# A change to a kernel

A Trainium2 kernel in raw Bass for eight cores. Each change is traced through the code before it is run; then its result is given, and at the end why.

## The inputs

From the reference program:

~~~python
kernel_name = 'mk_prb_d1_jaxref_1024_f3efc2'
def setup_inputs(seed: int = 0):
    np.random.seed(seed)
    _w = jnp.asarray
    def _L0_attn_setup():
        import jax, jax.numpy as jnp
        import numpy as np
        NUM_HEADS = 16
        DIM = 1024
        HARMONICS = 32
        B, L = (2, 2048)
        def holo_linear(x, basis, phase, amp):
            resonance = jnp.einsum('bli,hi->blh', x, basis)
            w = amp * jnp.cos(phase)
            return jnp.einsum('blh,oh->blo', resonance, w)
        key = jax.random.key(seed)
        ks = jax.random.split(key, 13)
        two_pi = 2.0 * np.pi
        def make_proj(k0, k1):
            basis = jax.random.normal(k0, (HARMONICS, DIM), dtype=jnp.float32)
            basis = basis / jnp.linalg.norm(basis, axis=1, keepdims=True)
            phase = jax.random.normal(k1, (DIM, HARMONICS), dtype=jnp.float32) * two_pi
            amp = jnp.ones((DIM, HARMONICS), dtype=jnp.float32) / HARMONICS
            return (basis, phase, amp)
        x = jax.random.normal(ks[0], (B, L, DIM), dtype=jnp.float32)
        bq, pq, aq = make_proj(ks[1], ks[2])
        bk, pk, ak = make_proj(ks[3], ks[4])
        bv, pv, av = make_proj(ks[5], ks[6])
        bo, po, ao = make_proj(ks[7], ks[8])
        return {'x': x, 'basis_q': bq, 'phase_q': pq, 'amp_q': aq, 'basis_k': bk, 'phase_k': pk, 'amp_k': ak, 'basis_v': bv, 'phase_v': pv, 'amp_v': av, 'basis_o': bo, 'phase_o': po, 'amp_o': ao}
    _L0_attn_in = _L0_attn_setup()
    def _L0_ffn_setup():
        import jax, jax.numpy as jnp
        import numpy as np
        B, S, D = (1, 2048, 1024)
        E, K, F = (8, 2, 1408)
        NS = 2
        SCALE = 2.5
        def _swiglu_mlp(x, wg, wu, wd):
            return jax.nn.silu(x @ wg) * (x @ wu) @ wd
        key = jax.random.key(seed)
        ks = jax.random.split(key, 8)
        s = 0.02
        return {'hidden_states': jax.random.normal(ks[0], (B, S, D), jnp.float32), 'gate_w': jax.random.normal(ks[1], (E, D), jnp.float32) * s, 'w_gate': jax.random.normal(ks[2], (E, D, F), jnp.float32) * s, 'w_up': jax.random.normal(ks[3], (E, D, F), jnp.float32) * s, 'w_down': jax.random.normal(ks[4], (E, F, D), jnp.float32) * s, 'sw_gate': jax.random.normal(ks[5], (D, F * NS), jnp.float32) * s, 'sw_up': jax.random.normal(ks[6], (D, F * NS), jnp.float32) * s, 'sw_down': jax.random.normal(ks[7], (F * NS, D), jnp.float32) * s}
    _L0_ffn_in = _L0_ffn_setup()
    _d = {
        "L0_attn_x": _L0_attn_in["x"],
        "L0_attn_basis_q": _L0_attn_in["basis_q"],
        "L0_attn_phase_q": _L0_attn_in["phase_q"],
        "L0_attn_amp_q": _L0_attn_in["amp_q"],
        "L0_attn_basis_k": _L0_attn_in["basis_k"],
        "L0_attn_phase_k": _L0_attn_in["phase_k"],
        "L0_attn_amp_k": _L0_attn_in["amp_k"],
        "L0_attn_basis_v": _L0_attn_in["basis_v"],
        "L0_attn_phase_v": _L0_attn_in["phase_v"],
        "L0_attn_amp_v": _L0_attn_in["amp_v"],
        "L0_attn_basis_o": _L0_attn_in["basis_o"],
        "L0_attn_phase_o": _L0_attn_in["phase_o"],
        "L0_attn_amp_o": _L0_attn_in["amp_o"],
        "L0_ffn_gate_w": _L0_ffn_in["gate_w"],
        "L0_ffn_w_gate": _L0_ffn_in["w_gate"],
        "L0_ffn_w_up": _L0_ffn_in["w_up"],
        "L0_ffn_w_down": _L0_ffn_in["w_down"],
        "L0_ffn_sw_gate": _L0_ffn_in["sw_gate"],
        "L0_ffn_sw_up": _L0_ffn_in["sw_up"],
        "L0_ffn_sw_down": _L0_ffn_in["sw_down"],
    }
    _x0 = _d["L0_attn_x"]
    _d["L0_attn_x"] = jax.random.normal(jax.random.fold_in(jax.random.key(seed), 1), (8, 2048, 1024), dtype=_x0.dtype)
    del _x0
    return _d
~~~

## The kernel

This version passes the check below. Parts that the changes do not touch are left out, as marked.

~~~python
import numpy as np
from contextlib import ExitStack
import concourse.bass as bass
import concourse.mybir as mybir
from concourse.bass_utils import run_bass_kernel_spmd
F32 = mybir.dt.float32
BF16 = mybir.dt.bfloat16
I32 = mybir.dt.int32
AF = mybir.ActivationFunctionType
ALU = mybir.AluOpType
AX = mybir.AxisListType.X
T = 2048
D = 1024
NC8 = 8
NT = 16
NTG = 4
NHEAD = 16
HARM = 32
E = 8
NFM = 11
NMOE = E * NFM
NFS = 22
NHID = NMOE + NFS
GSZ = 4
BIG = 100.0
EPS_LN = 1e-5
TWO_PI = 6.283185307179586
HALF_PI = 1.5707963267948966
INV_2PI = 1.0 / TWO_PI
PI_LO = 3.1415925
FBLK = ((0, 512), (512, 512), (1024, 384))
MT = NT
NEAR = 5
WPIECES = ((0, 1), (2, 3), (4,), (5,))
NG = NHEAD // 4
STEPS = [(qb, g, kc, pr) for qb in range(NTG) for g in range(NG)
         for kc in range(NT) for pr in range(2)]
NSTEP = len(STEPS)
NUNIT = NFS * NTG
FILL0, FILL1 = 2, 500
RK_UNIT = 4
WDA = 8
def blocks_done(s):
    return max(0, min(4 * NUNIT, (s + 1 - FILL0) * 4 * NUNIT // (FILL1 - FILL0)))
def step_of(q):
    return min(s for s in range(NSTEP) if blocks_done(s) > q)
def units_at(s, part):
    return [q // 4 for q in range(blocks_done(s - 1), blocks_done(s)) if q % 4 == part]
C_BQ, C_BK, C_BV, C_BO, C_GW, C_PH, C_AM, NPAR = 0, 256, 512, 768, 1024, 1088, 2112, 3136
SEM_NAMES = (
    "g_iota", "d_par", "v_self", "v_const", "v_cwred", "a_sin", "v_params", "v_w",
    "t_m", "v_m", "dx0", "dx1", "dx2", "dx3", "v_bn", "a_sd", "v_nb", "a_xn", "v_xnh", "g_xnl",
    "dxn0", "dxn1",
    "t_th", "t_tl", "a_fm", "a_xl", "t_g8", "v_lg", "t_k", "v_k", "t_rq", "a_rq",
    "t_qp", "a_qp", "v_cm", "t_cm", "v_mval", "t_bb", "v_bias",
    "v_sub", "a_exps", "v_comb", "v_mask", "t_rk", "v_rk", "v_addr", "v_nt", "d_ls", "d_list", "v_idx",
    "t_st", "a_exp", "t_pv", "v_pv", "v_rn", "t_ro", "a_ro",
    "dws0", "dws1", "dwd", "t_xg", "a_th", "v_h", "t_xu", "v_gl",
    "dxa", "dxb", "t_dn", "v_o", "doa", "dob",
# ... lines 60 to 63 left out
def build_nc():
    nc = bass.Bass("TRN2", target_bir_lowering=False)
    x_h = nc.dram_tensor("x", [T, D], F32, kind="ExternalInput")
    par_h = nc.dram_tensor("par", [128, NPAR], F32, kind="ExternalInput")
    w_gate_h = nc.dram_tensor("w_gate", [E, D, 1408], F32, kind="ExternalInput")
    w_up_h = nc.dram_tensor("w_up", [E, D, 1408], F32, kind="ExternalInput")
    w_down_h = nc.dram_tensor("w_down", [E, 1408, D], F32, kind="ExternalInput")
    sw_gate_h = nc.dram_tensor("sw_gate", [D, 2816], F32, kind="ExternalInput")
    sw_up_h = nc.dram_tensor("sw_up", [D, 2816], F32, kind="ExternalInput")
    sw_down_h = nc.dram_tensor("sw_down", [2816, D], F32, kind="ExternalInput")
    out_h = nc.dram_tensor("out", [T, D], F32, kind="ExternalOutput")
    xn_d = nc.dram_tensor("xn_d", [T, D], BF16, kind="Internal")
    list_d = nc.dram_tensor("list_d", [128 * 128, 2], F32, kind="Internal")
    def sb(name, shape, dtype, stack, side=None):
        if side is None:
            return stack.enter_context(nc.sbuf_tensor(name, shape, dtype))
        return stack.enter_context(nc.sbuf_tensor(name, shape, dtype, side=side))
    def pt(name, shape, dtype, stack):
        return stack.enter_context(nc.psum_tensor(name, shape, dtype))
# ... lines 83 to 87 left out
    bias128 = sb("bias128", [128, 1], F32, so)
    triu = sb("triu", [128, 128], BF16, so)
    ones_sq = sb("ones_sq", [128, 128], BF16, so)
# ... lines 91 to 148 left out
    st1p = ExitStack()
    p_th = [pt(f"p_th{b}", [128, 1024], BF16, st1p) for b in range(2)]
    p_tl = [pt(f"p_tl{b}", [128, 1024], BF16, st1p) for b in range(2)]
    p_q = [pt(f"p_q{b}", [128, 512], F32, st1p) for b in range(2)]
    p_g8 = [pt(f"p_g8{b}", [128, 512], F32, st1p) for b in range(2)]
    st1p.close()
    st1.close()
# ... lines 156 to 159 left out
    xnh_fm = sb("xnh_fm", [128, NC8 * T], BF16, st_x)
    st_x.close()
    wd_b = sb("wd_b", [128, (NFS - WDA) * D], BF16, st_g)
    sb("wd_rest", [128, NC8 * T - (NFS - WDA) * D], BF16, st_g)
    st_w = ExitStack()
    ws_g = [sb(f"ws_g{b}", [128, NC8 * 256], BF16, st_w) for b in range(2)]
    ws_u = [sb(f"ws_u{b}", [128, NC8 * 256], BF16, st_w) for b in range(2)]
    st_a = ExitStack()
    qp = sb("qp", [128, NG * T], BF16, st_a)
    resk4 = sb("resk4", [128, T], BF16, st_a)
    resv = sb("resv", [128, NT * HARM], BF16, st_a)
    gt4 = sb("gt4", [128, NG * 128], BF16, st_a)
    p_sb = [sb(f"p_sb{b}", [128, 1024], BF16, st_a) for b in range(4)]
    r_sb = sb("r_sb", [128, 512], F32, st_a)
    z_sb = sb("z_sb", [128, 512], F32, st_a)
    rz = sb("rz", [128, 512], F32, st_a)
    th = [sb(f"th{b}", [128, 512], F32, st_a) for b in range(2)]
    hg = [sb(f"hg{b}", [128, 512], F32, st_a) for b in range(2)]
    st2p = ExitStack()
    p_s = [pt(f"p_s{b}", [128, 1024], F32, st2p) for b in range(2)]
    p_pv = [pt(f"p_pv{b}", [128, 512], F32, st2p) for b in range(2)]
    p_f = [pt(f"p_f{b}", [128, 512], F32, st2p) for b in range(2)]
    st2p.close()
    st_a.close()
    st_w.close()
    st4 = ExitStack()
    x4 = [sb(f"x4_{b}", [128, D], F32, st4) for b in range(2)]
    o4 = [sb(f"o4_{b}", [128, D], F32, st4) for b in range(2)]
    st4p = ExitStack()
    p_o = [pt(f"p_o{b}", [128, 1024], F32, st4p) for b in range(2)]
    st4p.close()
    st4.close()
# ... lines 192 to 217 left out
    def v3(th):
        return th.ap().rearrange("p (i e) -> p i e", e=8)
    def b3(th16):
        return bass.AP(th16, 0, [[16, 128], [1, 16], [0, 8]])
    def fm(th, c, tg):
        return th[:, c * T + tg * 512: c * T + tg * 512 + 512]
    def expert_tiles(eng, e, count, tile, rest):
        def at(mark):
            return f"{eng.engine.name}_e{e}_{mark}"
# ... lines 227 to 255 left out
    def far_tail(eng, far):
        done = f"{eng.engine.name}_end"
        eng.br(done)
        for far_tiles in far:
            far_tiles()
        nc.switch_bb(done)
    def tile_counts(eng):
        regs = [eng.alloc_register(f"nt{e}_{eng.engine.name}") for e in range(E)]
        for e in range(E):
            eng.reg_load(regs[e], ntile[0:1, e:e + 1])
        return regs
    def slot_col(th, e, t, w=1):
        return th[:, (e * MT + t) * w:(e * MT + t + 1) * w]
    def weight_piece(e, j):
        b = e % 2
        if j < 4:
            dst, src = (weg[b], w_gate_h) if j < 2 else (weu[b], w_up_h)
            c0 = (j % 2) * 4
            return (dst.ap()[:, c0 * 1408:(c0 + 4) * 1408].rearrange("p (c f) -> p c f", c=4),
                    src[e, c0 * 128:(c0 + 4) * 128, :].rearrange("(c p) f -> p c f", p=128))
        f0, f1 = (0, 6) if j == 4 else (6, NFM)
        return (wed[b].ap()[:, f0 * D:f1 * D].rearrange("p (c f) -> p c f", c=f1 - f0),
                w_down_h[e, f0 * 128:f1 * 128, :].rearrange("(c p) f -> p c f", p=128))
    def wd_chunk(f):
        return (wd_a, f * D) if f < WDA else (wd_b, (f - WDA) * D)
    def tensor_program(te, S):
# ... lines 282 to 315 left out
        def project_k(tg):
            if tg >= 1:
                te.wait_ge(S["a_qp"], 4 * tg - 1)
            for c in range(NC8):
                mm = te.matmul(p_q[0][:, :], bask4[:, c * 128:(c + 1) * 128], fm(xnh_fm, c, tg),
                               start=(c == 0), stop=(c == NC8 - 1))
            mm.then_inc(S["t_k"], 1)
# ... lines 323 to 338 left out
        for i in range(NT):
# ... lines 340 to 354 left out
            if i >= 1:
                logits_and_v(i - 1)
            if i >= 4 and i % 4 == 0:
                project_k(i // 4 - 1)
            if i == 6:
                head_matrices()
            if i >= 7 and i % 4 == 3:
                project_q((i - 7) // 4)
        logits_and_v(NT - 1)
        project_k(NTG - 1)
        project_q(NTG - 1)
        te.wait_ge(S["v_cm"], 1)
        te.wait_ge(S["v_lg"], NT)
        for k in range(2):
            mm = te.transpose(p_g8[0][0:1, k * 128:(k + 1) * 128], cm2[:, k:k + 1], ident_f[:])
        mm.then_inc(S["t_cm"], 1)
        te.wait_ge(S["v_mval"], 1)
        te.matmul(p_g8[0][:, 256:257], onesrow[:], mval[:],
                  start=True, stop=True).then_inc(S["t_bb"], 1)
        te.wait_ge(S["v_bias"], 1)
        te.wait_ge(S["a_qp"], NG * NTG)
        def scores(s):
            qb, g, kc, pr = STEPS[s]
            if s >= 2:
                te.wait_ge(S["a_exp"], s - 1)
            for j in range(2):
                r0 = 32 * (2 * pr + j)
                mm = te.matmul(p_s[pr][:, j * 512:(j + 1) * 512],
                               resk4[r0:r0 + 32, kc * 128:(kc + 1) * 128],
                               qp[r0:r0 + 32, g * T + qb * 512:g * T + qb * 512 + 512],
                               start=True, stop=True)
            mm.then_inc(S["t_st"], 1)
        def weighted_values(s):
            qb, g, kc, pr = STEPS[s]
            te.wait_ge(S["a_exp"], s + 1)
            if kc == 0 and s >= 32:
                te.wait_ge(S["v_pv"], 4 * (s // 32 - 1) + 2 * pr + 2)
            for j in range(2):
                q = 64 * pr + 32 * j
                te.matmul(p_pv[pr][q:q + 32, :], resv[:, kc * HARM:(kc + 1) * HARM],
                          p_sb[s % 4][:, j * 512:(j + 1) * 512],
                          start=(kc == 0), stop=(kc == NT - 1))
            for j in range(2):
                q = 64 - 64 * pr + 32 * j
                mm = te.matmul(p_pv[pr][q:q + 32, :], ones_sq[:, 0:32],
                               p_sb[s % 4][:, j * 512:(j + 1) * 512],
                               start=(kc == 0), stop=(kc == NT - 1))
            mm.then_inc(S["t_pv"], 1)
        def gate_up_block(q):
            m, part = q // 4, q % 4
            f, tg = m // NTG, m % NTG
            b, f0 = (f // 2) % 2, (f % 2) * 128
            if part == 0:
                if m % 8 == 0:
                    te.wait_ge(S[f"dws{b}"], 32 * (f // 4 + 1))
                if m >= 1:
                    te.wait_ge(S["v_h"], m)
                if m == RK_UNIT:
                    te.wait_ge(S["v_mask"], 1)
                    te.matmul(p_f[0][:, 0:128], triu[:], msk[:], start=True, stop=False)
                    te.matmul(p_f[0][:, 0:128], ones_sq[:], cum2[:, 0:128],
                              start=False, stop=True)
                    te.matmul(p_f[0][:, 128:136], ones_sq[:], cum2[:, 128:136],
                              start=True, stop=True).then_inc(S["t_rk"], 1)
                    te.wait_ge(S["v_rk"], 1)
            elif part == 2 and m >= 1:
                te.wait_ge(S["v_gl"], m)
            ws = ws_g if part < 2 else ws_u
            for c in range(4 * (part % 2), 4 * (part % 2) + 4):
                mm = te.matmul(p_f[part // 2][:, :],
                               ws[b][:, c * 256 + f0:c * 256 + f0 + 128], fm(xnh_fm, c, tg),
                               start=(c == 0), stop=(c == NC8 - 1))
            if part == 1:
                mm.then_inc(S["t_xg"], 1)
            elif part == 3:
                mm.then_inc(S["t_xu"], 1)
        for s in range(NSTEP + 2):
            if s < NSTEP:
                scores(s)
            if s >= 2:
                weighted_values(s - 2)
            for q in range(blocks_done(s - 1), blocks_done(s)):
                gate_up_block(q)
        for tg in range(NTG):
            if tg == 0:
                te.wait_ge(S["v_pv"], 4 * NTG * NG)
            else:
                te.wait_ge(S["a_ro"], tg)
            te.wait_ge(S["v_rn"], NG * (tg + 1))
            for g in range(NG):
                mm = te.matmul(p_pv[0][:, :], gt4[:, g * 128:(g + 1) * 128],
                               qp[:, g * T + tg * 512:g * T + tg * 512 + 512],
                               start=(g == 0), stop=(g == NG - 1))
            mm.then_inc(S["t_ro"], 1)
        te.wait_ge(S["dwd"], 16)
        for i in range(NT):
            if i >= 2:
                te.wait_ge(S["v_o"], i - 1)
            for f in range(NFS):
                if i == 0 and f == WDA:
                    te.wait_ge(S["dwd"], 48)
                wd, off = wd_chunk(f)
                for half in range(2):
                    te.matmul(p_o[i % 2][:, half * 512:half * 512 + 512],
                              g_all[:, (i * NFS + f) * 128:(i * NFS + f + 1) * 128],
                              wd[:, off + half * 512:off + half * 512 + 512],
                              start=(f == 0), stop=False)
            if i % 4 == 0:
                te.wait_ge(S["a_ro"], i // 4 + 1)
            for half in range(2):
                mm = te.matmul(p_o[i % 2][:, half * 512:half * 512 + 512],
                               reso4[:, i * 128:(i + 1) * 128],
                               w_bd[:, half * 512:half * 512 + 512], start=False, stop=True)
            mm.then_inc(S["t_dn"], 1)
        counts = tile_counts(te)
        te.wait_ge(S["v_o"], NT)
        def x_transposes(bank, src, done):
            for c in range(NC8):
                mm = te.transpose(bank[:, c * 128:(c + 1) * 128], src[:, c * 128:(c + 1) * 128],
                                  ident_bf[:])
            mm.then_inc(done, 1)
# ... lines 476 to 478 left out
        for e in range(E):
            b = e % 2
            k0 = e * MT
            def tile(t, e=e, k0=k0, b=b):
# ... lines 483 to 490 left out
                def gate_up(blk):
                    n = 3 * k + blk
                    f0, fn = FBLK[blk]
                    if n >= 2:
                        te.wait_ge(S["a_si"], max(n - 1, 3 * k0))
                    for c in range(NC8):
                        mm = te.matmul(p_g[n % 2][:, 0:fn], xT[:, c * 128:(c + 1) * 128],
# ... lines 498 to 500 left out
                    if n >= 2:
                        te.wait_ge(S["v_g"], max(n - 1, 3 * k0))
                    if t == 0 and blk == 0:
                        te.wait_ge(S[f"dwu{b}"], 32 * (e // 2 + 1))
# ... lines 505 to 508 left out
                    mm.then_inc(S["t_u"], 1)
                def g_transposes(blk, bank):
                    te.wait_ge(S["v_g"], 3 * k + blk + 1)
                    f0, fn = FBLK[blk]
                    for q in range(fn // 128):
                        mm = te.transpose(bank[:, q * 128:(q + 1) * 128],
                                          g_tm[k % 2][:, f0 + q * 128:f0 + (q + 1) * 128],
                                          ident_bf[:])
                    mm.then_inc(S["t_gt"], 1)
                def down(lo, hi):
                    for f in range(lo, hi):
                        for half in range(2):
                            mm = te.matmul(p_y[half][:, :], gT[k % 2][:, f * 128:(f + 1) * 128],
                                           wed[b][:, f * D + half * 512:f * D + half * 512 + 512],
                                           start=(f == 0), stop=(f == NFM - 1))
                            if f == NFM - 1:
                                mm.then_inc(S["t_y"], 1)
# ... lines 526 to 529 left out
                if t >= 1:
                    te.wait_ge(S["a_x0"], min(e + 2, E))
                g_transposes(0, p_gt)
                gate_up(2)
# ... lines 534 to 558 left out
            def rest(n, e=e, k0=k0):
                te.wait_ge(S["t_y"], 2 * (k0 + n))
                if n < MT:
                    te.sem_inc(S["t_g"], 3 * (MT - n))
                    te.sem_inc(S["t_u"], 3 * (MT - n))
                    te.sem_inc(S["t_gt"], 3 * (MT - n))
                    te.sem_inc(S["t_y"], 2 * (MT - n))
                if n < MT - 1:
                    te.sem_inc(S["t_x1"], MT - 1 - n)
            far.append(expert_tiles(te, e, counts[e], tile, rest))
        far_tail(te, far)
    def vector_program(v, S):
        own = 0
        def chain(inst):
            nonlocal own
            own += 1
            inst.then_inc(S["v_self"], 1)
# ... lines 576 to 580 left out
        v.tensor_single_scalar(triu[:], iota2d[:], 0.0, ALU.is_gt)
        v.memset(ones_sq[:], 1.0).then_inc(S["v_const"], 1)
        def stats(i):
            b = i % 2
            v.wait_ge(S[f"dx{i % 4}"], 16 * (i // 4 + 1))
            chain(v.bn_stats(bst[b][:, 0:6], x_tm[i % 4][:, 0:512]))
            chain(v.bn_stats(bst[b][:, 6:12], x_tm[i % 4][:, 512:1024]))
            v.wait_ge(S["v_self"], own)
            v.bn_aggr(mv[b][:], bst[b][:]).then_inc(S["v_bn"], 1)
        def rstd_nbias(i):
            b = i % 2
            v.wait_ge(S["a_sd"], i + 1)
            if i >= 2:
                v.wait_ge(S["a_xn"], i - 1)
            chain(v.reciprocal(rstd[b][:], std[b][:]))
            v.wait_ge(S["v_self"], own)
            v.tensor_scalar(nbias[b][:], mv[b][:, 0:1], rstd[b][:], -1.0, ALU.mult,
                            ALU.mult).then_inc(S["v_nb"], 1)
        P = par[:, C_PH:C_PH + 1024]
        def cos_turns():
            v.wait_ge(S["d_par"], 16)
            chain(v.tensor_scalar(cw_t[:], P, HALF_PI, INV_2PI, ALU.add, ALU.mult))
            v.wait_ge(S["v_self"], own)
            chain(v.tensor_copy(cw_k[:], cw_t[:]))
            v.wait_ge(S["v_self"], own)
            chain(v.tensor_copy(cw_f[:], cw_k[:]))
            chain(v.tensor_single_scalar(cw_t[:], P, HALF_PI, ALU.add))
        def cos_reduce():
            v.wait_ge(S["v_self"], own)
            chain(v.scalar_tensor_tensor(cw_t[:], cw_f[:], -TWO_PI, cw_t[:], ALU.mult, ALU.add))
            v.wait_ge(S["v_self"], own)
            chain(v.tensor_single_scalar(cw_f[:], cw_t[:], PI_LO, ALU.is_gt))
            v.wait_ge(S["v_self"], own)
            chain(v.scalar_tensor_tensor(cw_t[:], cw_f[:], -TWO_PI, cw_t[:], ALU.mult, ALU.add))
        def cos_clamp():
            v.wait_ge(S["v_self"], own)
            chain(v.tensor_single_scalar(cw_f[:], cw_t[:], -PI_LO, ALU.is_lt))
            v.wait_ge(S["v_self"], own)
            chain(v.scalar_tensor_tensor(cw_t[:], cw_f[:], TWO_PI, cw_t[:], ALU.mult, ALU.add))
            v.wait_ge(S["v_self"], own)
            v.tensor_scalar(cw_t[:], cw_t[:], PI_LO, -PI_LO, ALU.min,
                            ALU.max).then_inc(S["v_cwred"], 1)
        def cos_weights():
            v.wait_ge(S["a_sin"], 1)
            v.tensor_tensor(w_bf[:], cw_f[:], par[:, C_AM:C_AM + 1024],
                            ALU.mult).then_inc(S["v_w"], 1)
        def col(c0, n):
            return par[:, c0:c0 + NC8 * n].rearrange("p (c h) -> p c h", c=NC8)
        rhs_v = rhs48.ap().rearrange("p (c h) -> p c h", c=NC8)
        def bases():
# ... lines 631 to 641 left out
            v.tensor_copy(rhs_v[:, :, 8:16],
                          gwd.ap().rearrange("p (c h) -> p c h", c=NC8)).then_inc(S["v_params"], 1)
        def matrices_out():
            v.wait_ge(S["t_m"], 2)
            v.tensor_copy(w_am[:], p_q[0][0:32, :]).then_inc(S["v_m"], 1)
            v.tensor_copy(gt4[:], p_q[1][:, :]).then_inc(S["v_m"], 1)
        def logits_out(i):
            v.wait_ge(S["t_g8"], i + 1)
            v.tensor_reduce(lg_all[:, i * 8:(i + 1) * 8],
                            bass.AP(p_g8[i % 2], 0, [[512, 128], [1, 8], [8, 2]]), AX, ALU.add)
            v.tensor_copy(resv[:, i * HARM:(i + 1) * HARM],
                          p_g8[i % 2][:, 16:48]).then_inc(S["v_lg"], 1)
        def keys_out(tg):
            v.wait_ge(S["t_k"], tg + 1)
            v.tensor_copy(resk4[:, tg * 512:(tg + 1) * 512], p_q[0][:, :]).then_inc(S["v_k"], 1)
            v.wait_ge(S["v_k"], tg + 1)
            chain(v.tensor_reduce(colmax[:, 16 + tg:17 + tg], resk4[:, tg * 512:(tg + 1) * 512],
                                  AX, ALU.max, apply_absolute_value=True))
        def query_max(tg):
            for g in range(NG):
                v.wait_ge(S["a_qp"], 4 * tg + g + 1)
                chain(v.tensor_reduce(colmax[:, 4 * tg + g:4 * tg + g + 1],
                                      qp[:, g * T + tg * 512:g * T + tg * 512 + 512],
                                      AX, ALU.max, apply_absolute_value=True))
# ... lines 666 to 704 left out
        chain(v.tensor_reduce(cm2[:, 0:1], colmax[:, 0:16], AX, ALU.max))
        v.tensor_reduce(cm2[:, 1:2], colmax[:, 16:20], AX, ALU.max).then_inc(S["v_cm"], 1)
        v.wait_ge(S["t_cm"], 1)
        chain(v.tensor_reduce(mrow[:, 0:2], p_g8[0][0:1, 0:256].rearrange("p (k t) -> p k t", k=2),
# ... lines 709 to 719 left out
        def route_shift():
            v.wait_ge(S["v_lg"], NT)
            chain(v.tensor_reduce(m16[:], v3(lg_all), AX, ALU.max))
            v.wait_ge(S["v_self"], own)
            v.tensor_tensor(v3(s_all), v3(lg_all), b3(m16), ALU.subtract).then_inc(S["v_sub"], 1)
# ... lines 725 to 762 left out
        def route_counts():
            chain(v.memset(cum2[:, 0:8], 0.0))
            v.wait_ge(S["v_self"], own)
            chain(v.tensor_copy(cum[:, 8:136], msk[:]))
            chain(v.tensor_copy(cum2[:, 8:16], msk[:, 0:8]))
            v.wait_ge(S["v_self"], own)
            chain(v.tensor_tensor(cum2[:, 16:136], cum[:, 16:136], cum[:, 8:128], ALU.add))
            v.wait_ge(S["v_self"], own)
            chain(v.tensor_copy(cum[:, 8:24], cum2[:, 8:24]))
            chain(v.tensor_tensor(cum[:, 24:136], cum2[:, 24:136], cum2[:, 8:120], ALU.add))
            v.wait_ge(S["v_self"], own)
            chain(v.tensor_copy(cum2[:, 8:40], cum[:, 8:40]))
            chain(v.tensor_tensor(cum2[:, 40:136], cum[:, 40:136], cum[:, 8:104], ALU.add))
            v.wait_ge(S["v_self"], own)
            chain(v.tensor_copy(cum[:, 8:72], cum2[:, 8:72]))
            chain(v.tensor_tensor(cum[:, 72:136], cum2[:, 72:136], cum2[:, 8:72], ALU.add))
            v.wait_ge(S["v_self"], own)
            v.tensor_copy(cum2[:, 8:136], cum[:, 8:136]).then_inc(S["v_mask"], 1)
        def route_weights():
            v.wait_ge(S["v_self"], own)
            chain(v.tensor_tensor(rw16[:], m16[:], m2_16[:], ALU.add))
            v.wait_ge(S["v_self"], own)
            chain(v.tensor_single_scalar(rw16[:], rw16[:], 1e-20, ALU.add))
            v.wait_ge(S["v_self"], own)
            chain(v.reciprocal(rw16[:], rw16[:]))
            v.wait_ge(S["v_self"], own)
            chain(v.tensor_single_scalar(rw16[:], rw16[:], 2.5, ALU.mult))
            chain(v.tensor_tensor(v3(mk1), v3(mk1), b3(m16), ALU.mult))
            chain(v.tensor_tensor(v3(mk2), v3(mk2), b3(m2_16), ALU.mult))
            v.wait_ge(S["v_self"], own)
            chain(v.tensor_tensor(comb_all[:], mk1[:], mk2[:], ALU.add))
            v.wait_ge(S["v_self"], own)
            v.tensor_tensor(slot_ent.ap().rearrange("p (i e w) -> p i e w", e=8, w=2)[:, :, :, 1],
                            v3(comb_all), b3(rw16), ALU.mult).then_inc(S["v_comb"], 1)
        def route_ranks():
            v.wait_ge(S["t_rk"], 1)
            chain(v.tensor_copy(nrow[:], p_f[0][:, 128:136]))
            v.tensor_copy(rank[:], p_f[0][:, 0:128]).then_inc(S["v_rk"], 1)
            v.wait_ge(S["v_rk"], 1)
        def route_slots():
            v.wait_ge(S["v_self"], own)
            v.wait_ge(S["g_iota"], 4)
            chain(v.tensor_tensor(spos[:], tokid[:], rank[:], ALU.subtract))
            chain(v.tensor_single_scalar(nrow_i[:], nrow[:], 127.0, ALU.add))
            v.wait_ge(S["v_self"], own)
            chain(v.tensor_tensor(v3(spos), v3(spos),
                                  bass.AP(nrow, 0, [[8, 128], [0, 16], [1, 8]]), ALU.add))
            chain(v.tensor_single_scalar(nrow_i[:], nrow_i[:], 7, ALU.arith_shift_right))
            v.wait_ge(S["v_self"], own)
            chain(v.tensor_tensor(rank[:], rank[:], spos[:], ALU.subtract))
            v.tensor_single_scalar(ntile[:], nrow_i[:], 1, ALU.max).then_inc(S["v_nt"], 1)
            v.wait_ge(S["v_self"], own)
            chain(v.tensor_tensor(rank[:], rank[:], msk[:], ALU.mult))
            v.wait_ge(S["v_self"], own)
            chain(v.tensor_tensor(spos_i[:], spos[:], rank[:], ALU.add))
            v.wait_ge(S["v_self"], own)
            chain(v.tensor_single_scalar(stile[:], spos_i[:], 7, ALU.arith_shift_right))
            chain(v.tensor_scalar(slot_addr[:], spos_i[:], 127, 7, ALU.bitwise_and,
                                  ALU.logical_shift_left))
            v.wait_ge(S["v_self"], own)
            chain(v.tensor_copy(rank[:], slot_addr[:]))
            chain(v.tensor_copy(spos[:], stile[:]))
            v.wait_ge(S["v_self"], own)
            chain(v.tensor_tensor(rank[:], rank[:], spos[:], ALU.add))
            v.wait_ge(S["v_self"], own)
            chain(v.tensor_tensor(slot_addr[:], rank[:], eoff[:], ALU.add))
            v.tensor_copy(slot_ent.ap().rearrange("p (i w) -> p i w", w=2)[:, :, 0],
                          tokid[:]).then_inc(S["v_addr"], 1)
        def swish(m):
            b = m % 2
            v.wait_ge(S["a_th"], m + 1)
            if m >= 2:
                v.wait_ge(S["v_gl"], m - 1)
            v.scalar_tensor_tensor(hg[b][:], th[b][:], 1.0, p_f[0][:, :], ALU.add,
                                   ALU.mult).then_inc(S["v_h"], 1)
        def swiglu(m):
            b, f, tg = m % 2, m // NTG, m % NTG
            v.wait_ge(S["t_xu"], m + 1)
            v.wait_ge(S["v_h"], m + 1)
            v.scalar_tensor_tensor(
                bass.AP(g_all, (4 * tg * NFS + f) * 128, [[NFS * T, 128], [NFS * 128, 4], [1, 128]]),
                hg[b].ap().rearrange("p (i t) -> p i t", i=4), 0.5,
                p_f[1].ap().rearrange("p (i t) -> p i t", i=4), ALU.mult,
                ALU.mult).then_inc(S["v_gl"], 1)
        def take_pair(n, pr):
            r0 = 64 * pr
            v.wait_ge(S["t_pv"], 32 * n + 31 + pr)
            if n >= 1:
                v.wait_ge(S["v_rn"], n)
            v.tensor_copy(r_sb[r0:r0 + 64, :], p_pv[pr][r0:r0 + 64, :]).then_inc(S["v_pv"], 1)
            v.tensor_copy(z_sb[r0:r0 + 64, :],
                          p_pv[pr][64 - r0:128 - r0, :]).then_inc(S["v_pv"], 1)
        def invert(n, part):
            v.wait_ge(S["v_pv"], 4 * n + 4)
            if n >= 1:
                v.wait_ge(S["v_rn"], n)
            chain(v.reciprocal(rz[:, part * 128:part * 128 + 128],
                               z_sb[:, part * 128:part * 128 + 128]))
        def normalise(n):
            qb, g = n // NG, n % NG
            v.wait_ge(S["v_self"], own)
            v.wait_ge(S["t_pv"], 32 * n + 32)
            v.tensor_tensor(qp[:, g * T + qb * 512:g * T + qb * 512 + 512], r_sb[:], rz[:],
                            ALU.mult).then_inc(S["v_rn"], 1)
        v.wait_ge(S["dxn0"], 128)
        v.wait_ge(S["dxn1"], 128)
        for s in range(NSTEP + 8):
            n, k = (s - 32) // 32, (s - 32) % 32
            if n >= 0:
                if k < 2:
                    take_pair(n, k)
                elif k < 6:
                    invert(n, k - 2)
                elif k == 6:
                    normalise(n)
            if s == 0:
                route_shift()
            elif s == 2:
                route_first()
            elif s == 6:
                route_second()
            elif s == 10:
                route_counts()
            elif s == 14:
                route_weights()
            if s < NSTEP:
                for m in units_at(s, 1):
                    swish(m)
                for m in units_at(s, 3):
                    swiglu(m)
            if s == step_of(4 * RK_UNIT):
                route_ranks()
            elif s == step_of(4 * RK_UNIT) + 4:
                route_slots()
        v.wait_ge(S["d_list"], 16)
        v.tensor_copy(tok_idx[:], list_sb.ap().rearrange("p (i w) -> p i w", w=2)[:, :, 0]
                      ).then_inc(S["v_idx"], 1)
        for i in range(NT):
            b = i % 2
            v.wait_ge(S["dxa"] if b == 0 else S["dxb"], 16 * (i // 2 + 1))
            if i >= 2:
                v.wait_ge(S["doa"] if b == 0 else S["dob"], 16 * (i // 2))
            v.wait_ge(S["t_dn"], i + 1)
            v.tensor_tensor(o4[b][:], x4[b][:], p_o[b][:, :], ALU.add).then_inc(S["v_o"], 1)
        counts = tile_counts(v)
        far = []
        for e in range(E):
            k0 = e * MT
            def tile(t, e=e, k0=k0):
                k = k0 + t
                def glu(blk):
                    n = 3 * k + blk
                    f0, fn = FBLK[blk]
                    v.wait_ge(S["t_u"], n + 1)
                    v.wait_ge(S["a_si"], n + 1)
                    if blk == 0 and k >= 2:
                        v.wait_ge(S["t_gt"], max(3 * (k - 1), 3 * k0))
                    v.scalar_tensor_tensor(g_tm[k % 2][:, f0:f0 + fn], silu[n % 2][:, 0:fn],
                                           list_sb[:, 2 * k + 1:2 * k + 2],
                                           p_u[n % 2][:, 0:fn],
                                           ALU.mult, ALU.mult).then_inc(S["v_g"], 1)
                def g_copy(blk, bank):
                    f0, fn = FBLK[blk]
                    v.wait_ge(S["t_gt"], 3 * k + blk + 1)
                    if blk == 0 and k >= 2:
                        v.wait_ge(S["t_y"], max(2 * (k - 1), 2 * k0))
                    v.tensor_copy(gT[k % 2][:, f0:f0 + fn], bank[:, 0:fn]).then_inc(S["v_gt"], 1)
                glu(0)
                glu(1)
# ... lines 932 to 941 left out
            def rest(n, e=e, k0=k0):
                v.wait_ge(S["v_y"], k0 + n)
                if n < MT:
                    v.sem_inc(S["v_g"], 3 * (MT - n))
                    v.sem_inc(S["v_gt"], 3 * (MT - n))
                    v.sem_inc(S["v_y"], MT - n)
            far.append(expert_tiles(v, e, counts[e], tile, rest))
        far_tail(v, far)
    def scalar_program(s, S):
        s.dma_start(par[:, :], par_h[:, :]).then_inc(S["d_par"], 16)
        s.wait_ge(S["v_const"], 1)
        def evict(i):
            b = i % 2
            s.wait_ge(S["t_th"], i + 1)
            s.activation(xnh_fm.ap().rearrange("p (c t) -> p c t", c=NC8)
                         [:, :, i * 128:(i + 1) * 128],
                         p_th[b].ap().rearrange("p (c t) -> p c t", c=NC8),
                         AF.Copy).then_inc(S["a_fm"], 1)
            s.wait_ge(S["t_tl"], i + 1)
            if i >= 2:
                s.wait_ge(S["t_g8"], i - 1)
            s.activation(xnl_t[b][:], p_tl[b][:, :], AF.Copy).then_inc(S["a_xl"], 1)
        def queries_out(tg):
            s.wait_ge(S["t_rq"], tg + 1)
            if tg >= 2:
                s.wait_ge(S["t_qp"], 4 * (tg - 1))
            s.activation(resq[tg % 2][:], p_q[1][0:HARM, :], AF.Copy).then_inc(S["a_rq"], 1)
            for g in range(NG):
                s.wait_ge(S["t_qp"], 4 * tg + g + 1)
                s.activation(qp[:, g * T + tg * 512:g * T + tg * 512 + 512], p_q[g % 2][:, :],
                             AF.Copy).then_inc(S["a_qp"], 1)
        def std_dev(i):
            s.wait_ge(S["v_bn"], i + 1)
            if i >= 2:
                s.wait_ge(S["v_nb"], i - 1)
            s.activation(std[i % 2][:], mv[i % 2][:, 1:2], AF.Sqrt,
                         bias=epsln[:]).then_inc(S["a_sd"], 1)
        std_dev(0)
        for i in range(NT):
            b = i % 2
            s.wait_ge(S["v_nb"], i + 1)
            if i >= 2:
                s.wait_ge(S["g_xnl"], i - 1)
            s.activation(xn_f[b][:], x_tm[i % 4][:], AF.Identity, scale=rstd[b][:],
                         bias=nbias[b][:]).then_inc(S["a_xn"], 1)
            if i + 1 < NT:
                std_dev(i + 1)
            if i >= 1:
                evict(i - 1)
            if i == 4:
                s.wait_ge(S["v_cwred"], 1)
                s.activation(cw_f[:], cw_t[:], AF.Sin, scale=-1.0).then_inc(S["a_sin"], 1)
            if i >= 8 and i % 4 == 0:
                queries_out((i - 8) // 4)
        evict(NT - 1)
        queries_out(NTG - 2)
        queries_out(NTG - 1)
        s.wait_ge(S["v_bias"], 1)
        for k in range(NSTEP):
            s.wait_ge(S["t_st"], k + 1)
            if k >= 4:
                s.wait_ge(S["t_pv"], k - 3)
            s.activation(p_sb[k % 4][:], p_s[k % 2][:, :], AF.Exp,
                         scale=0.125, bias=bias128[:]).then_inc(S["a_exp"], 1)
            if k == 1:
                s.wait_ge(S["v_sub"], 1)
                s.activation(s_all[:], s_all[:], AF.Exp).then_inc(S["a_exps"], 1)
            for m in units_at(k, 1):
                s.wait_ge(S["t_xg"], m + 1)
                if m >= 2:
                    s.wait_ge(S["v_h"], m - 1)
                s.activation(th[m % 2][:], p_f[0][:, :], AF.Tanh,
                             scale=0.5).then_inc(S["a_th"], 1)
        for tg in range(NTG):
            s.wait_ge(S["t_ro"], tg + 1)
            s.activation(reso4[:, tg * 512: tg * 512 + 512], p_pv[0][:, :],
                         AF.Copy).then_inc(S["a_ro"], 1)
        s.wait_ge(S["v_nt"], 1)
        counts = tile_counts(s)
        s.wait_ge(S["v_o"], NT)
        s.wait_ge(S["t_x0"], 1)
        s.activation(xgT0[0][:], p_gt[:, :], AF.Copy).then_inc(S["a_x0"], 1)
        far = []
        for e in range(E):
            k0 = e * MT
            def tile(t, e=e, k0=k0):
                k = k0 + t
                for blk, (f0, fn) in enumerate(FBLK):
                    n = 3 * k + blk
                    s.wait_ge(S["t_g"], n + 1)
                    if n >= 2:
                        s.wait_ge(S["v_g"], max(n - 1, 3 * k0))
                    s.activation(silu[n % 2][:, 0:fn], p_g[n % 2][:, 0:fn],
                                 AF.Silu).then_inc(S["a_si"], 1)
# ... lines 1036 to 1049 left out
            def rest(n, e=e, k0=k0):
                s.wait_ge(S["a_y"], k0 + n)
                if n < MT:
                    s.sem_inc(S["a_si"], 3 * (MT - n))
                    s.sem_inc(S["a_y"], MT - n)
                if n < MT - 1:
                    s.sem_inc(S["a_x1"], MT - 1 - n)
            far.append(expert_tiles(s, e, counts[e], tile, rest))
        far_tail(s, far)
    def gpsimd_program(g, S):
# ... lines 1060 to 1067 left out
        def load_pair(p):
            b = p % 2
            for ws, src in ((ws_g[b], sw_gate_h), (ws_u[b], sw_up_h)):
                g.dma_start(ws.ap().rearrange("p (c f) -> p c f", c=NC8),
                            src[:, p * 256:(p + 1) * 256].rearrange("(c p) f -> p c f", p=128)
                            ).then_inc(S[f"dws{b}"], 16)
        def load_down(dst, f0, f1):
            g.dma_start(dst.rearrange("p (c f) -> p c f", c=f1 - f0),
                        sw_down_h[f0 * 128:f1 * 128, :].rearrange("(c p) f -> p c f", p=128)
                        ).then_inc(S["dwd"], 16)
        def scatter_slots(j0, j1):
            for j in range(j0, j1):
                g.indirect_dma_start(list_d[:, :],
                                     bass.IndirectOffsetOnAxis(ap=slot_addr[:, j:j + 1], axis=0),
                                     slot_ent[:, 2 * j:2 * j + 2], None).then_inc(S["d_ls"], 16)
# ... lines 1083 to 1098 left out
        for p in range(2, NFS // 2):
            g.wait_ge(S["t_xu"], 8 * (p - 1))
            load_pair(p)
            if p < 5:
                scatter_slots(32 * (p - 1), 32 * p)
        g.wait_ge(S["t_xu"], NUNIT)
        load_down(wd_b[:, 0:7 * D], WDA, WDA + 7)
        load_down(wd_b[:, 7 * D:14 * D], WDA + 7, NFS)
        def load_piece(e, j):
            dst, src = weight_piece(e, j)
            g.dma_start(dst, src).then_inc(S[f"dw{'gguudd'[2 * (j // 2)]}{e % 2}"], 16)
        def gather(dst, e, t, done):
            g.indirect_dma_start(dst[:, :], None, xn_d[:, :],
                                 bass.IndirectOffsetOnAxis(ap=slot_col(tok_idx, e, t), axis=0)
                                 ).then_inc(S[done], 16)
        g.wait_ge(S["v_rn"], NTG * NG)
        g.wait_ge(S["t_ro"], NTG)
        for j in range(4):
            load_piece(0, j)
# ... lines 1118 to 1128 left out
        counts = tile_counts(g)
        g.wait_ge(S["v_o"], NT)
        g.wait_ge(S["doa"], 128)
        g.wait_ge(S["dob"], 128)
        far = []
        for e in range(E):
            k0 = e * MT
            def load_next(t, e=e):
                if e + 1 < E:
                    for j in WPIECES[t]:
                        load_piece(e + 1, j)
            def tile(t, e=e, k0=k0, load_next=load_next):
# ... lines 1141 to 1147 left out
                if 1 <= t and t + 2 < MT:
                    g.wait_ge(S["t_x1"], 15 * e + (t if t >= 3 else 0))
                    gather(xgr[t % 2], e, t + 2, f"d_gr{t % 2}_{e}")
                if t == 0 and e >= 1:
# ... lines 1152 to 1177 left out
    def sync_program(sy, S):
# ... lines 1179 to 1189 left out
        sy.dma_start(list_sb[:, :], list_d.ap().rearrange("(p r) w -> p (r w)", p=128)
                     ).then_inc(S["d_list"], 16)
        sy.wait_ge(S["t_xu"], NUNIT)
        for i in range(2):
            sy.dma_start(x4[i][:, :], x_h[i * 128:(i + 1) * 128, :]
                         ).then_inc(S["dxa"] if i == 0 else S["dxb"], 16)
        for i in range(NT):
            b = i % 2
            sy.wait_ge(S["v_o"], i + 1)
            if i + 2 < NT:
                sy.dma_start(x4[b][:, :], x_h[(i + 2) * 128:(i + 3) * 128, :]
                             ).then_inc(S["dxa"] if b == 0 else S["dxb"], 16)
            sy.dma_start(out_h[i * 128:(i + 1) * 128, :], o4[b][:, :]
                         ).then_inc(S["doa"] if b == 0 else S["dob"], 16)
        sy.wait_ge(S["doa"], 16 * (NT // 2))
        sy.wait_ge(S["dob"], 16 * (NT // 2))
    with ExitStack() as st_sem:
        S = {nm: st_sem.enter_context(nc.semaphore(nm)) for nm in SEM_NAMES}
# ... lines 1208 to 1214 left out
_NC_CACHE = None
def kernel(**inputs):
    global _NC_CACHE
    if _NC_CACHE is None:
        _NC_CACHE = build_nc()
# ... lines 1220 to 1229 left out
    def f32(name):
        return np.asarray(inputs["L0_attn_" + name], dtype=np.float32)
    def chunked(a, n):
        return a.reshape(NC8, 128, n).transpose(1, 0, 2).reshape(128, NC8 * n)
    def quarters(a):
        return a.reshape(4, 256, HARM).transpose(0, 2, 1).reshape(128, 256)
# ... lines 1236 to 1249 left out
~~~

## The check

Each version is built for the chip and then run in the instruction-level simulator with its race detector on. The run must end, and the outputs must be finite and agree with the reference within bounds. A version can fail by a data race, a semaphore race, a deadlock, NaN or inf, wrong values, a read of memory that it has not written, or a refusal by the build. The simulator fills memory that was never written with NaN and refuses most reads of bytes that still belong to an earlier tile.

## Change 1, to the kernel above

~~~diff
--- before.py
+++ after.py
@@ -33,15 +33,17 @@
 NEAR = 5
 WPIECES = ((0, 1), (2, 3), (4,), (5,))
 NG = NHEAD // 4
-STEPS = [(qb, g, kc, pr) for qb in range(NTG) for g in range(NG)
-         for kc in range(NT) for pr in range(2)]
-NSTEP = len(STEPS)
+KEYS = [(qb, g, kc) for qb in range(NTG) for g in range(NG) for kc in range(NT)]
+NKEY = len(KEYS)
+NSTEP = 2 * NKEY
 NUNIT = NFS * NTG
-FILL0, FILL1 = 2, 500
+FILL0, FILL1 = 1, 250
 RK_UNIT = 4
 WDA = 8
 def blocks_done(s):
-    return max(0, min(4 * NUNIT, (s + 1 - FILL0) * 4 * NUNIT // (FILL1 - FILL0)))
+    def after(k):
+        return max(0, min(4 * NUNIT, (k + 1 - FILL0) * 4 * NUNIT // (FILL1 - FILL0)))
+    return after(s // 2)
 def step_of(q):
     return min(s for s in range(NSTEP) if blocks_done(s) > q)
 def units_at(s, part):
@@ -374,7 +376,8 @@
         te.wait_ge(S["v_bias"], 1)
         te.wait_ge(S["a_qp"], NG * NTG)
         def scores(s):
-            qb, g, kc, pr = STEPS[s]
+            qb, g, kc = KEYS[s // 2]
+            pr = s % 2
             if s >= 2:
                 te.wait_ge(S["a_exp"], s - 1)
             for j in range(2):
@@ -384,21 +387,17 @@
                                qp[r0:r0 + 32, g * T + qb * 512:g * T + qb * 512 + 512],
                                start=True, stop=True)
             mm.then_inc(S["t_st"], 1)
-        def weighted_values(s):
-            qb, g, kc, pr = STEPS[s]
-            te.wait_ge(S["a_exp"], s + 1)
-            if kc == 0 and s >= 32:
-                te.wait_ge(S["v_pv"], 4 * (s // 32 - 1) + 2 * pr + 2)
-            for j in range(2):
-                q = 64 * pr + 32 * j
-                te.matmul(p_pv[pr][q:q + 32, :], resv[:, kc * HARM:(kc + 1) * HARM],
-                          p_sb[s % 4][:, j * 512:(j + 1) * 512],
-                          start=(kc == 0), stop=(kc == NT - 1))
-            for j in range(2):
-                q = 64 - 64 * pr + 32 * j
-                mm = te.matmul(p_pv[pr][q:q + 32, :], ones_sq[:, 0:32],
-                               p_sb[s % 4][:, j * 512:(j + 1) * 512],
-                               start=(kc == 0), stop=(kc == NT - 1))
+        def weighted_values(k):
+            kc = KEYS[k][2]
+            te.wait_ge(S["a_exp"], 2 * k + 2)
+            if kc == 0 and k >= NT:
+                te.wait_ge(S["v_pv"], 2 * (k // NT))
+            for bank, lhs in ((p_pv[0], resv[:, kc * HARM:(kc + 1) * HARM]),
+                              (p_pv[1], ones_sq[:, 0:32])):
+                for j in range(4):
+                    mm = te.matmul(bank[32 * j:32 * j + 32, :], lhs,
+                                   p_sb[(2 * k + j // 2) % 4][:, (j % 2) * 512:(j % 2) * 512 + 512],
+                                   start=(kc == 0), stop=(kc == NT - 1))
             mm.then_inc(S["t_pv"], 1)
         def gate_up_block(q):
             m, part = q // 4, q % 4
@@ -431,13 +430,13 @@
         for s in range(NSTEP + 2):
             if s < NSTEP:
                 scores(s)
-            if s >= 2:
-                weighted_values(s - 2)
+            if s % 2 == 1 and s >= 3:
+                weighted_values((s - 3) // 2)
             for q in range(blocks_done(s - 1), blocks_done(s)):
                 gate_up_block(q)
         for tg in range(NTG):
             if tg == 0:
-                te.wait_ge(S["v_pv"], 4 * NTG * NG)
+                te.wait_ge(S["v_pv"], 2 * NTG * NG)
             else:
                 te.wait_ge(S["a_ro"], tg)
             te.wait_ge(S["v_rn"], NG * (tg + 1))
@@ -844,16 +843,14 @@
                 hg[b].ap().rearrange("p (i t) -> p i t", i=4), 0.5,
                 p_f[1].ap().rearrange("p (i t) -> p i t", i=4), ALU.mult,
                 ALU.mult).then_inc(S["v_gl"], 1)
-        def take_pair(n, pr):
-            r0 = 64 * pr
-            v.wait_ge(S["t_pv"], 32 * n + 31 + pr)
+        def take_group(n):
+            v.wait_ge(S["t_pv"], NT * (n + 1))
             if n >= 1:
                 v.wait_ge(S["v_rn"], n)
-            v.tensor_copy(r_sb[r0:r0 + 64, :], p_pv[pr][r0:r0 + 64, :]).then_inc(S["v_pv"], 1)
-            v.tensor_copy(z_sb[r0:r0 + 64, :],
-                          p_pv[pr][64 - r0:128 - r0, :]).then_inc(S["v_pv"], 1)
+            v.tensor_copy(r_sb[:], p_pv[0][:, :]).then_inc(S["v_pv"], 1)
+            v.tensor_copy(z_sb[:], p_pv[1][:, :]).then_inc(S["v_pv"], 1)
         def invert(n, part):
-            v.wait_ge(S["v_pv"], 4 * n + 4)
+            v.wait_ge(S["v_pv"], 2 * n + 2)
             if n >= 1:
                 v.wait_ge(S["v_rn"], n)
             chain(v.reciprocal(rz[:, part * 128:part * 128 + 128],
@@ -861,7 +858,7 @@
         def normalise(n):
             qb, g = n // NG, n % NG
             v.wait_ge(S["v_self"], own)
-            v.wait_ge(S["t_pv"], 32 * n + 32)
+            v.wait_ge(S["t_pv"], NT * (n + 1))
             v.tensor_tensor(qp[:, g * T + qb * 512:g * T + qb * 512 + 512], r_sb[:], rz[:],
                             ALU.mult).then_inc(S["v_rn"], 1)
         v.wait_ge(S["dxn0"], 128)
@@ -869,9 +866,9 @@
         for s in range(NSTEP + 8):
             n, k = (s - 32) // 32, (s - 32) % 32
             if n >= 0:
-                if k < 2:
-                    take_pair(n, k)
-                elif k < 6:
+                if k == 1:
+                    take_group(n)
+                elif 2 <= k < 6:
                     invert(n, k - 2)
                 elif k == 6:
                     normalise(n)
@@ -885,14 +882,14 @@
                 route_counts()
             elif s == 14:
                 route_weights()
+            if s == step_of(4 * RK_UNIT):
+                route_ranks()
             if s < NSTEP:
                 for m in units_at(s, 1):
                     swish(m)
                 for m in units_at(s, 3):
                     swiglu(m)
-            if s == step_of(4 * RK_UNIT):
-                route_ranks()
-            elif s == step_of(4 * RK_UNIT) + 4:
+            if s == step_of(4 * RK_UNIT) + 4:
                 route_slots()
         v.wait_ge(S["d_list"], 16)
         v.tensor_copy(tok_idx[:], list_sb.ap().rearrange("p (i w) -> p i w", w=2)[:, :, 0]
@@ -1000,7 +997,7 @@
         for k in range(NSTEP):
             s.wait_ge(S["t_st"], k + 1)
             if k >= 4:
-                s.wait_ge(S["t_pv"], k - 3)
+                s.wait_ge(S["t_pv"], k // 2 - 1)
             s.activation(p_sb[k % 4][:], p_s[k % 2][:, :], AF.Exp,
                          scale=0.125, bias=bias128[:]).then_inc(S["a_exp"], 1)
             if k == 1:
~~~

### Trace

1. The hunks, in diff order.
- Constants: `STEPS` becomes `KEYS` (256 entries) and `NSTEP = 2 * NKEY` stays 512. `FILL0, FILL1` become 1, 250. `blocks_done(s)` now depends on `s // 2`.
- `scores`: takes `pr = s % 2`. Touches `p_s`, `qp`, `resk4`, `t_st`.
- `weighted_values(k)`: one call per key block, values to `p_pv[0]`, sums to `p_pv[1]`, one `t_pv` increment.
- TensorE loop: the call moves to odd `s >= 3`; the final wait is `v_pv` at 32.
- `take_group` replaces `take_pair`; `invert` and `normalise` get new thresholds.
- Vector loop: slot k == 1 takes, 2 to 5 invert, 6 normalises. `route_ranks` moves ahead of `swish`/`swiglu`.
- ScalarE: the `p_sb` reuse wait becomes `k // 2 - 1`.

2. Enumeration. The old list had `pr` innermost, so entry s was (qb, g, kc, s % 2). `KEYS[s // 2]` with `pr = s % 2` gives the same: s = 0 is kc 0 pr 0, s = 33 is group 1, kc 0, pr 1, and s = 511 is the last kc with pr 1. `scores` writes the same bytes, and its wait `a_exp >= s - 1` covers the Exp of s - 2 on the same `p_s[pr]`.

3. Fill schedule. `after(k)` = k * 352 // 249. k = -1 gives 0, k = 0 gives 0, k = 1 gives 1, k = 2 gives 2, k = 3 gives 4, k = 12 gives 16, k = 13 gives 18, k = 249 gives 352. Blocks appear only at even s, one or two at a time, and all 352 are done at s = 498. Every block is still issued exactly once, and `units_at` uses the same function on ScalarE and VectorE.

4. Can two blocks in one step lock up? The possible pairs are parts (0,1), (1,2), (2,3), (3,0). Part 0 of unit m waits `v_h >= m`, which is `swish(m-1)` at block 4m - 3, three blocks earlier and so in an earlier step. Part 2 waits `v_gl >= m`, from block 4m - 1 against 4m + 2, also three blocks apart. Parts 1 and 3 never share a step, so `swish` before `swiglu` creates no inversion. ScalarE's Tanh waits `t_xg >= m + 1` after its own Exp k; TensorE reaches that block after `scores(k)`, which needs only Exps up to k - 2. No cycle.

5. Unit 4 is the special case. Blocks 16 and 17 both fall at k = 13, so `step_of(16)` = 26 and `swish(4)` is also at s = 26. TensorE in block 16 increments `t_rk` and waits `v_rk >= 1` before block 17. Would VectorE sit in `swish(4)` first, waiting for a Tanh that needs block 17? The moved `if s == step_of(4 * RK_UNIT): route_ranks()` runs before the units, so `v_rk` comes first. `swiglu(3)` is at block 15, k = 12, s = 24. `v_mask` is produced at s = 10. `route_slots` still runs, at s = 30, after the ranks.

6. The contents of `p_f[0]` around the ranks: the triu matmul follows `v_h >= 4`, so `swish(3)` has read the bank, and `swish(3)` itself waited for Tanh 3. Block 16's gate matmuls follow `v_rk`, raised by the second of two in-order copies from that bank. The move changes neither neighbour's memory.

7. The new `weighted_values`. For j = 0..3, `p_sb[(2 * k + j // 2) % 4]` and half `j % 2`. k = 0 reads slots 0, 0, 1, 1; k = 1 reads 2, 2, 3, 3; k = 255 has steps 510, 511, slots 2 and 3. Head j came from `r0 = 32 * (2 * pr + j)`, so output rows 32j match `qp` rows. `a_exp >= 2 * k + 2` covers both Exps.

8. Accumulation bits. Each bank holds four groups in four different 32-partition quadrants, each with `start=(kc == 0)`. The Trainium skill's PSUM page says a first matmul clears bits only over its bank and the quadrants it writes, and groups in different quadrants are independent. Output starts 0, 32, 64, 96 with 32 columns each are legal column tiles; K is 128, so no differing row tiles write one bank. Output is 512 fp32, exactly one bank.

9. `p_sb` reuse. Exp k overwrites the slot of step k - 4, belonging to pair k // 2 - 2, whose completion makes `t_pv` = k // 2 - 1. k = 4 and 5 wait 1; k = 6 waits 2; k = 511 waits 254. Only the last of eight matmuls increments; the tensor engine page of the Trainium skill states that matmuls complete in program order, so that covers all eight. Is there a cycle? Exp 4 needs `weighted_values(0)` at s = 3, which needs `a_exp >= 2`; `scores(5)` needs 4. `weighted_values(1)` at s = 5 needs 4, before Exp 6 needs it. It moves.

10. Handing `p_pv` over. `take_group(n)` at vector step 32n + 33 waits `t_pv >= 16(n+1)`, raised by pair 16n + 15, issued at TensorE step 32n + 33. Pair 16(n+1) is at step 32n + 35 and waits `v_pv >= 2(n+1)`, both copies of group n. With n = 0: 16, then 2. With n = 7: 128, then 16. With n = 15: 256, taken at s = 513, where the loop bound of 514 also issues pair 255. VectorE needs nothing from TensorE beyond step 33 to raise it, and TensorE's earlier blocks need only earlier vector steps. Neither bank is read by VectorE while TensorE writes it.

11. SBUF side. `take_group(n)` waits `v_rn >= n`; `normalise(n-1)` itself waited `v_self` for all reciprocals, so `r_sb` and `z_sb` are both free. Both copies are full 128 partitions, fp32, starting at partition 0. `invert` waits `v_pv >= 2n + 2`, both copies. `normalise` writes a `qp` region whose last reader is `scores(32n + 31)`; pair 16n + 15 is issued after it, so `t_pv >= 16(n+1)` orders it. At n = 15, normalise is at s = 518, below 520.

12. Tail. `v_pv >= 32` is 16 groups times two; then `p_pv[0]` is overwritten by the output-side matmuls. `v_rn >= 4` through 16 is unchanged. No printed `t_pv` or `v_pv` threshold is left at the old scale.

13. Stage-1 bank reuse. `p_pv` lies on the `p_q` banks and `p_f` on the `p_g8` banks. Block 0 now comes at s = 2 instead of 3, still after `v_bias`, `v_lg` and `a_qp >= 16`. Block 0 waits `dws0 >= 32`; the code issuing the first two weight pairs is partly left out, as are parts of `sync_program` and `project_q`, so any unseen wait there stays open. The printed `load_pair` waits on `t_xu` keep their meaning.

14. Weighing. Every renumbered count matches its producer, head rows pair with their sums, and the doubled block at unit 4 is met by the moved `route_ranks`. The riskiest new access is the next group's start write into both `p_pv` banks, closed by `te.wait_ge(S["v_pv"], 2 * (k // NT))`. The forecast is a pass, with the left-out gpsimd and sync lines as the remaining risk.

Verdict before the run: it passes the check (chance of passing: 90 in 100).

### Result

The version passed the check. It also gave the right result on a Trainium2 chip.

## Why change 1 passed

A near version failed with a data race:

~~~text
PsumBankConflict: PSUM bank conflict (core 0): Activation READ(p_s) and the earlier PE WRITE(p_s) both use PSUM bank 0, partitions 0-31, and nothing orders them: the earlier instruction is PE instruction #632 and engine Activation is only synchronized with PE instructions through #631.
Prior Instruction I-815 :  PE Matmult out=[dt.float32@p_s_set+256:[[2048, 128], [1, 256]]] in=[dt.bfloat16@qp_set+256:[[8192, 32], [1, 256]], dt.bfloat16@resk4_set:[[2048, 32], [1, 128]]] start_tensor_calc=True stop_tensor_calc=True tile_size=(32, 128) tile_position=(0, 0) 
[cut]
~~~

From that version to this one (the hunks that bear on the fault; 5 others are left out):

~~~diff
--- before.py
+++ after.py
@@ -180,5 +179,5 @@
     hg = [sb(f"hg{b}", [128, 512], F32, st_a) for b in range(2)]
     st2p = ExitStack()
-    p_s = pt("p_s", [128, 2048], F32, st2p)
+    p_s = [pt(f"p_s{b}", [128, 1024], F32, st2p) for b in range(2)]
     p_pv = [pt(f"p_pv{b}", [128, 512], F32, st2p) for b in range(2)]
     p_f = [pt(f"p_f{b}", [128, 512], F32, st2p) for b in range(2)]
@@ -379,13 +378,12 @@
         def scores(s):
             qb, g, kc = KEYS[s // 2]
-            half = s % 2
+            pr = s % 2
             if s >= 2:
                 te.wait_ge(S["a_exp"], s - 1)
-            for j in range(4):
-                r0 = 32 * j
-                q0 = g * T + qb * 512 + half * 256
-                mm = te.matmul(p_s[:, j * 512 + half * 256:j * 512 + half * 256 + 256],
+            for j in range(2):
+                r0 = 32 * (2 * pr + j)
+                mm = te.matmul(p_s[pr][:, j * 512:(j + 1) * 512],
                                resk4[r0:r0 + 32, kc * 128:(kc + 1) * 128],
-                               qp[r0:r0 + 32, q0:q0 + 256],
+                               qp[r0:r0 + 32, g * T + qb * 512:g * T + qb * 512 + 512],
                                start=True, stop=True)
             mm.then_inc(S["t_st"], 1)
@@ -1001,9 +999,6 @@
             if k >= 4:
                 s.wait_ge(S["t_pv"], k // 2 - 1)
-            q0 = (k % 2) * 256
-            s.activation(p_sb[(k // 2) % 2].ap().rearrange("p (j t) -> p j t", j=4)
-                         [:, :, q0:q0 + 256],
-                         p_s.ap().rearrange("p (j t) -> p j t", j=4)[:, :, q0:q0 + 256],
-                         AF.Exp, scale=0.125, bias=bias128[:]).then_inc(S["a_exp"], 1)
+            s.activation(p_sb[k % 4][:], p_s[k % 2][:, :], AF.Exp,
+                         scale=0.125, bias=bias128[:]).then_inc(S["a_exp"], 1)
             if k == 1:
                 s.wait_ge(S["v_sub"], 1)
~~~

The easiest place to break is the overlap of scores with Exp. TensorE may issue `scores(s)` once `te.wait_ge(S["a_exp"], s - 1)` holds, so only Exp s - 2 is finished and Exp s - 1 may still be reading. The wait is enough only if consecutive steps use different PSUM banks. Here `p_s` is two tensors of 1024 fp32, two banks each, and `pr = s % 2` sends adjacent steps to different tensors.

The near version kept that wait but made `p_s` one `[128, 2048]` tensor. `half * 256` then split each of its four banks between even and odd steps. Its message shows this: a PE write at `p_s_set+256` (the odd half, j = 0) on bank 0, partitions 0-31, beside an Activation read of the same bank, synchronised only through PE #631 while the write is #632. That the reader is the Exp of the preceding even step is likely; the message does not name it. The columns are disjoint, but the PSUM page of the Trainium skill says different addresses in the same bank and quadrant still collide, and the message applies that rule.

The renumbered counts also hold: `v_pv` reaches 2(n + 1) before key block 16(n + 1) restarts both `p_pv` banks, and `route_ranks` raises `v_rk` before `swish(4)` waits, all at s = 26.

The trace in hindsight. The forecast was right. Step 2 decided it for the scores: it matched the `a_exp` wait to the Exp of s - 2 on the same `p_s[pr]`. It did not say that the other `p_s` tensor lies in other banks, which is what the near version lost. Steps 5, 9 and 10 close the unit 4 order, the `p_sb` reuse and the `p_pv` handover; recounted, 16, 18, 254, 256 and step 513 all agree with the code. Step 13 left a doubt over unprinted lines; the pass shows no fault there in the simulator, and the chip result was right.

To carry over. When a change re-splits a PSUM buffer that one engine fills while another drains, check that the two steps allowed to overlap use different banks (or different 32-partition quadrants); disjoint columns of one bank do not suffice.
